# A change to a kernel

A Trainium2 kernel in raw Bass. Each change is traced through the code before it is run; then its result is given, and at the end why.

## The inputs

From the reference program:

~~~python
kernel_name = 'mk_gnn_preln_d2_gnn_r8_460af6'
~~~

The reference program's inputs, by name, type and shape:

~~~text
x: float32 [1250, 512]
src: int32 [21250]
dst: int32 [21250]
node_vec1: float32 [1250, 1]
L0_gnn_f_w1: float32 [64, 16]
L0_gnn_f_b1: float32 [16]
L0_gnn_f_w2: float32 [16, 16]
L0_gnn_f_b2: float32 [16]
L0_gnn_s1_w: float32 [4, 16, 512]
L0_gnn_s1_b: float32 [4, 512]
L0_gnn_b1_w: float32 [4, 16, 512]
L0_gnn_b1_b: float32 [4, 512]
L0_gnn_wq: float32 [4, 512, 512]
L0_gnn_bq: float32 [4, 512]
L0_gnn_wk: float32 [4, 512, 512]
L0_gnn_bk: float32 [4, 512]
L0_gnn_wv: float32 [4, 512, 512]
L0_gnn_bv: float32 [4, 512]
L0_gnn_wo: float32 [4, 512, 512]
L0_gnn_bo: float32 [4, 512]
L0_gnn_s2_w: float32 [4, 16, 512]
L0_gnn_s2_b: float32 [4, 512]
L0_gnn_b2_w: float32 [4, 16, 512]
L0_gnn_b2_b: float32 [4, 512]
L0_gnn_m_w1: float32 [4, 512, 512]
L0_gnn_m_b1: float32 [4, 512]
L0_gnn_m_w2: float32 [4, 512, 512]
L0_gnn_m_b2: float32 [4, 512]
L1_gnn_W1: float32 [512, 512]
L1_gnn_b1: float32 [512]
L1_gnn_W2: float32 [512, 512]
L1_gnn_b2: float32 [512]
~~~

## The kernel

This version passes the check below. Parts that the changes do not touch are left out, as marked.

~~~python
from contextlib import ExitStack
import concourse.bass as bass
from concourse import mybir
ALU = mybir.AluOpType
ACT = mybir.ActivationFunctionType
F32 = mybir.dt.float32
F32R = mybir.dt.float32r
F16 = mybir.dt.float16
BF16 = mybir.dt.bfloat16
I32 = mybir.dt.int32
AX_X = mybir.AxisListType.X
N = 1250
D = 512
E = 21250
# ... lines 15 to 19 left out
T = 125
NT = N // T
# ... lines 22 to 24 left out
EC = E // T
TRIO = 3
ECP = EC + TRIO
# ... lines 28 to 35 left out
COLS = [(0, 512), (512, 1024), (1024, N)]
PIECES = [(0, 4), (4, 8), (8, NT)]
AHEAD = 2
AHEAD_OF = "sb y yT yTp zC v_e ct ct_t ct_e ttr Te zB k_e Tp q_st qg wa vt".split()
LOW_ROWS = 112
def build(nc, x, src, dst, node_vec1, f_w1, f_b1, f_w2, f_b2, s1_w, s1_b, b1_w, b1_b, wq, bq, wk, bk, wv, bv,
          wo, bo, s2_w, s2_b, b2_w, b2_b, m_w1, m_b1, m_w2, m_b2, g_W1, g_b1, g_W2, g_b2, out):
    counts_dram = nc.dram_tensor("counts_scratch", [N, N], F32, kind="Internal").ap()
    q_dram = nc.dram_tensor("q_scratch", [NC, 128, KD * W], F32, kind="Internal").ap()
    bias_dram = nc.dram_tensor("edge_bias_scratch", [N, N], F32, kind="Internal").ap()
    with ExitStack() as ctx:
# ... lines 47 to 62 left out
        r_kv = region(2 * 4 * KD * N + 2 * 4 * NT * D)
        kT = place("kT", [128, 2, KD, N], F32R, r_kv)
        V = place("V", [T, 2, NT, D], F32R, r_kv + 2 * 4 * KD * N)
        pbuf = sb("pbuf", [T, 2 * N])
# ... lines 67 to 69 left out
        r_pt = region(2 * 2 * 4 * NT * W + 2 * 4 * N)
# ... lines 71 to 74 left out
        bt = place("bt", [T, 2, N], F32, r_bt)
# ... lines 76 to 93 left out
        condS = sb("condS", [KC, N], F32R)
        condc = sb("condc", [KC, W], F32R)
        ident = sb("ident", [128, 128])
# ... lines 97 to 127 left out
                cur[0] += (n * (2 if dt in (F16, BF16) else 4) + 31) // 32 * 32
                assert cur[0] <= end + 31, (name, cur[0] - start)
                return place(name, shape, dt, here)
            return pack
        kv_end = r_kv + 2 * 4 * (KD * N + NT * D)
        late = packer(r_kv, r_kv + 4 * KD * D)
        disb = late("disb", [128, N])
        ones = late("ones", [T, 128])
        behind_w1 = packer(r_kv + 4 * KD * D, r_kv + 4 * 3 * KD * D)
        behind_h = packer(r_kv + 4 * 8 * KD * D, kv_end)
        in_wmS = packer(r_kv + 4 * 3 * KD * D, r_kv + 4 * 8 * KD * D)
        counts = [place_in(f"counts{t}", [T, N]) for t, place_in in
                  enumerate([behind_w1] * 3 + [behind_h] * 3 + [in_wmS] * 4)]
        aggT = in_wmS("aggT", [128, KD, N])
        yT2 = place("yT2", [128, 2, KD, W], F32R, r_kv + 4 * 7 * KD * D)
        hs = place("hs", [T, NT, D], F32, r_wm)
        W2 = place("W2", [128, KD, D], F32, r_pt + 2 * 4 * KD * D)
        xs = place("xs", [T, 8, D], F32, r_pt + 3 * 4 * KD * D)
        late2 = packer(r_pt + 5 * 4 * KD * D, r_bt + 2 * 4 * N)
        diags = late2("diags", [T, N])
        early = packer(r_kv, kv_end)
        early2 = packer(r_bt, r_bt + 2 * 4 * N)
        embT = early2("embT", [2 * NFREQ, N])
        h1T = early("h1T", [C, N])
        oh_src = early("oh_src", [T, 2 * TRIO, N], BF16)
        oh_dst = early("oh_dst", [T, 2 * TRIO, T + 1], BF16)
        iota16 = early("iota16", [T, N], F16)
        iota_i = early("iota_i", [T, N], I32)
        zeros16 = early("zeros16", [T, D], BF16)
        edge_i = early("edge_i", [128, 4, T], I32)
        edge_f = early("edge_f", [128, 4, T])
        edgeT = early("edgeT", [T, 2, ECP])
        nb = early("nb", [2 * NFREQ, N])
        ph = early("ph", [2 * NFREQ, N])
        phr = early("phr", [2 * NFREQ, N])
        condT = early("condT", [C + 1, N])
        blocks = packer(kv_end - 4 * (4 * N + 24), kv_end)
        cblk = [blocks(f"cblk{i}", [T, NT, T]) for i in range(2)]
        ct = [blocks(f"ct{i}", [T, N])[:, :] for i in range(2)]
        in_wm = packer(r_wm, r_wm + 4 * 3 * KD * D)
        c_rows = [in_wm(f"c_rows{i}", [T, N]) for i in range(2)]
        b_rows = [in_wm(f"b_rows{i}", [T, N]) for i in range(2)]
        early3 = packer(r_qg, r_qg + 2 * 4 * KD * W)
        stats_all = early3("stats_all", [T, NT, 6])
        mv_all = early3("mv_all", [T, NT, 2])
        fw1 = early("fw1", [2 * NFREQ, C])
        fw2 = early("fw2", [C, C])
        fb = early("fb", [C, 2])
        freq_i = early("freq_i", [2 * NFREQ, 1], I32)
        freq = early("freq", [2 * NFREQ, 1])
        offs = early("offs", [2 * NFREQ, 1])
        brow = early("brow", [3 * L * KD + KD, 128])
        low_i = early("low_i", [128, NT + 1], I32)
        low = early("low", [128, NT + 1])
        mm_ = early("mm_", [128, 2, 6])
        cand = early("cand", [128, 2, 2 * NT])
        rel = early("rel", [128, 2, 2 * NT])
        red = early("red", [2 * NT, 1])
        rtab = early("rtab", [1, 6 * NT])
        tab = early("tab", [1, 3 * NT], I32)
        tab0 = early("tab0", [1, NT], I32)
        ps = ctx.enter_context(nc.psum_tensor("ps", [128, 8, 512], F32))
        psf = ps[:, :, :].rearrange("p b n -> p (b n)")
        ACC = (0, 1536)
        ps_S = psf[0:T, 0:N]
        ps_sb = ps[0:T, 0:4, :].rearrange("p (u a) n -> p u a n", u=2)
        ps_T = ps[:, 3:6, :]
        ps_yT = ps[:, 4:6, :]
        ps_q = ps[:, 6:8, :]
        CONSTS = 16
        EARLY_CONSTS = 8
        s = {}
        for name in ("x_ld edge_ld small_ld brow_ld ident consts edge_f edge_t edgeT brow_t cols emb_u emb_r emb_f emb emb_h "
                     "h1 cond_mm condT rm rel cand cand_t red red_t tab prefix tabi onehot0 onehot1 oh_used0 oh_used1 ct_mm ct ct_t ct_e "
                     "i_st c_ld0 c_ld1 bln bmask bdone bst_out0 bst_out1 cnt_out0 cnt_out1 condS0 condS lnhi lnS onesr "
                     "bn stats lnv r0 nw xn sb ysc y yTp yT condc condc_used "
                     "ldA ldLN ldO ldM ldM2 woh woS oTh q_mm q_e k_mm k_e v_mm v_e "
                     "zb zm S ttr exp dmx rden P Tp Te PV oT wo_mm zB st0 st1 qg qgh q_st q_ld khi vt vhi Thi wa_hi wa wm_hi wmS yThi hhi hraw ldG "
                     "h_mm h_e o_mm zC "
                     "g_cnt g_cnt2 g_x zx g_nb g_A g_dg g_diag g_bc g_disb g_hs_mm g_hs g_ag g_agd g_agT g_ft g_fin g_fz g_out z0 settled").split():
            s[name] = sem(name)
        block = ctx.enter_context(nc.Block())
        def rows(ap2):
            return ((0, LOW_ROWS), (LOW_ROWS, T))
        def settled(eng):
            eng.sem_inc(s["settled"], 1)
        @block.sync
        def _(sp):
            def move(to, of, name):
                for a, b in ((0, LOW_ROWS), (LOW_ROWS, T)):
                    sp.dma_start(to[a:b], of[a:b]).then_inc(s[name], 16)
            sp.dma_start(edge_i[0:128, 0, :], src[0:128 * T].rearrange("(j p) -> j p", p=T)).then_inc(s["edge_ld"], 16)
            sp.dma_start(edge_i[0:EC - 128, 1, :], src[128 * T:E].rearrange("(j p) -> j p", p=T)).then_inc(s["edge_ld"], 16)
            sp.dma_start(edge_i[0:128, 2, :], dst[0:128 * T].rearrange("(j p) -> j p", p=T)).then_inc(s["edge_ld"], 16)
            sp.dma_start(edge_i[0:EC - 128, 3, :], dst[128 * T:E].rearrange("(j p) -> j p", p=T)).then_inc(s["edge_ld"], 16)
            sp.dma_start(nb[:, :], node_vec1.rearrange("n a -> a n").to_broadcast([2 * NFREQ, N])).then_inc(s["small_ld"], 16)
            sp.dma_start(fw1[:, :], f_w1).then_inc(s["small_ld"], 16)
            sp.dma_start(fw2[:, :], f_w2).then_inc(s["small_ld"], 16)
            sp.dma_start(fb[:, 0:1], f_b1.rearrange("(c a) -> c a", a=1)).then_inc(s["small_ld"], 16)
            sp.dma_start(fb[:, 1:2], f_b2.rearrange("(c a) -> c a", a=1)).then_inc(s["small_ld"], 16)
            for i, b in enumerate((bq, bk, m_b1)):
                sp.dma_start(brow[i * L * KD:(i + 1) * L * KD, :], b.rearrange("l (k p) -> (l k) p", p=128)).then_inc(s["brow_ld"], 16)
            sp.dma_start(brow[3 * L * KD:3 * L * KD + KD, :], g_b1.rearrange("(k p) -> k p", p=128)).then_inc(s["brow_ld"], 16)
            for t in range(NT):
                move(z[:, t, :], x[t * T:(t + 1) * T, :], "x_ld")
            def load_w(slot, w, name):
                sp.dma_start(slot, w.rearrange("(k p) n -> p k n", p=128)).then_inc(s[name], 16)
            def lay(w, l):
                return w[bass.ds(l, 1)].rearrange("a k n -> (a k) n") if not isinstance(l, int) else w[l]
            def row(b, l):
                return b[bass.ds(l, 1), :] if not isinstance(l, int) else b[l:l + 1, :]
            def load_attn(l, to):
                load_w(to[:, 0], lay(wv, l), "ldA")
                load_w(to[:, 1], lay(wk, l), "ldA")
                load_w(to[:, 2], lay(wq, l), "ldA")
                sp.dma_start(bvb[:, :], row(bv, l).to_broadcast([T, D])).then_inc(s["ldA"], 16)
            def load_ln(l, sw, sbias, bw, bbias):
                for q in (0, 32, 64):
                    sp.dma_start(lnw[q:q + C, 0, :], lay(sw, l)).then_inc(s["ldLN"], 16)
                    sp.dma_start(lnw[q + C:q + C + 1, 0, :], row(sbias, l)).then_inc(s["ldLN"], 16)
                    sp.dma_start(lnw[q:q + C, 1, :], lay(bw, l)).then_inc(s["ldLN"], 16)
                    sp.dma_start(lnw[q + C:q + C + 1, 1, :], row(bbias, l)).then_inc(s["ldLN"], 16)
            def load_o(l):
                load_w(WO, lay(wo, l), "ldO")
                sp.dma_start(bob[:, :], row(bo, l).to_broadcast([T, D])).then_inc(s["ldO"], 16)
            def load_m(l):
                load_w(wm[:, 2], lay(m_w1, l), "ldM")
                sp.dma_start(b2b[:, :], row(m_b2, l).to_broadcast([T, D])).then_inc(s["ldM"], 16)
            def load_bias(g, u):
                for a, b in ((0, LOW_ROWS), (LOW_ROWS, T)):
# ... lines 258 to 267 left out
            for t in range(NT):
                sp.wait_ge(s["ct_e"], AHEAD + 3 * (t + 1))
                move(by_tile[:, :, t * T:(t + 1) * T], cblk[t % 2], f"cnt_out{t % 2}")
# ... lines 271 to 285 left out
            def layer(l, last, first=False):
                if first:
# ... lines 288 to 305 left out
                if first:
# ... lines 307 to 357 left out
        def _(pool):
# ... lines 359 to 361 left out
            for ring in range(2):
                pool.sem_inc(s[f"oh_used{ring}"], TRIO)
            g.memset(ident[:, :], 0.0).then_inc(s["ident"], 1)
            pool.wait_ge(s["ident"], 1)
            g.affine_select(out=ident[:, :], in_=ident[:, :], compare_op=ALU.not_equal, fill=1.0, base=0,
                            pattern=[[-1, 128]], channel_multiplier=1).then_inc(s["ident"], 1)
            g.iota(iota_i[:, :], pattern=[[1, N]], base=0, channel_multiplier=0).then_inc(s["consts"], 1)
# ... lines 369 to 381 left out
            g.memset(edgeT[:, :, EC:ECP], -1.0).then_inc(s["consts"], 1)
            pool.wait_ge(s["consts"], 8)
            g.memset(zeros16[:, :], 0.0).then_inc(s["consts"], 1)
# ... lines 385 to 485 left out
                    cond_chunk(2 * NC * l + c + 1, c + 1)
                    v_split(l, c)
                pool.wait_ge(s["v_mm"], NC * (l + 1))
                settled(pool)
                q_head(l * NC, 0)
                v_split(l, NC - 1)
                for h in range(1, H):
                    q_head(l * NC, h)
                split_wo(l)
                with pool.Fori(0, NC - 1) as g_:
                    G = l * NC + g_
                    for h in range(H):
                        pool.wait_ge(s["S"], UNITS * G + 2 * h + 2)
                        q_head(G + 1, h)
                    attn_bias(l, g_)
                attn_bias(l, NC - 1)
                split_ln(2 * l + 1)
                cond_chunk(2 * NC * l + NC, 0)
                mlp_bias(l, 0)
                cond_chunk(2 * NC * l + NC + 1, 1)
                for c in range(NC):
                    h_low(l, c, (0, 1))
                    if c + 2 < NC:
                        cond_chunk(2 * NC * l + NC + c + 2, c + 2)
                    elif c + 2 == NC and not last:
                        split_ln(2 * l + 2)
                        cond_chunk(2 * NC * (l + 1), 0)
                    h_low(l, c, (2, 3))
                    if c + 1 < NC:
                        mlp_bias(l, c + 1)
                    if last and c > 0:
                        add_x(c - 1)
                    if c == 1:
                        pool.wait_ge(s["wmS"], 2 * l + 2)
                    if 0 < c < 4 and not (last and c > 1):
                        split_wa(wa_raw, l + 1, c - 1, 0 if last else 3 - c, 32 if last else 64, KD)
            for i in range(2):
                pool.wait_ge(s[f"cnt_out{i}"], NT * 16)
            with pool.Fori(0, L - 1) as l:
                layer(l, False)
            layer(L - 1, True)
            add_x(NC - 1)
            g.memset(ones[:, :], 1.0).then_inc(s["onesr"], 1)
        @block.scalar
        def _(act):
            sc = nc.scalar
            act.wait_ge(s["emb_f"], 1)
            sc.activation(embT[:, :], phr[:, :], ACT.Sin, scale=6.2831850).then_inc(s["emb"], 1)
            act.wait_ge(s["consts"], CONSTS)
            act.wait_ge(s["emb_h"], 3)
            act.wait_ge(s["small_ld"], 16 * 5)
            sc.activation(h1T[:, :], psf[0:C, ACC[1]:ACC[1] + N], ACT.Silu, bias=fb[:, 0:1]).then_inc(s["h1"], 1)
            sc.preload_act_table_set("natural_log_exp_and_others")
            act.wait_ge(s["cond_mm"], 3)
            for a, b in COLS:
                sc.activation(condT[0:C, a:b], psf[0:C, ACC[1] + a:ACC[1] + b], ACT.Identity, bias=fb[:, 1:2]).then_inc(s["condT"], 1)
            def count_out(t):
                act.wait_ge(s["ct_mm"], t + 1)
                if t >= 2:
                    act.wait_ge(s["ct_t"], AHEAD + 3 * (t - 1))
                sc.activation(ct[t % 2], psf[0:T, ACC[t % 2]:ACC[t % 2] + N], ACT.Copy, accum_out=deg[:, t:t + 1]).then_inc(s["ct"], 1)
            def blocks_out(t):
                if t >= 2:
                    act.wait_ge(s[f"cnt_out{t % 2}"], 32 * (t // 2))
                for p, (a, b) in enumerate(PIECES):
                    act.wait_ge(s["ct_t"], AHEAD + (t * 3 + p + 1))
                    sc.activation(cblk[t % 2][:, a:b, :], ps_q[0:T, p % 2, 0:(b - a) * T].rearrange("p (t n) -> p t n", n=T),
                                  ACT.Copy).then_inc(s["ct_e"], 1)
            def bias_halves(i):
                act.wait_ge(s[f"c_ld{i % 2}"], 32 * (i // 2 + 1))
                if i >= 2:
                    act.wait_ge(s[f"bst_out{i % 2}"], 32 * (i // 2))
                sc.activation(b_rows[i % 2][:, :], c_rows[i % 2][:, :], ACT.Ln, bias=ln_at[:, :]).then_inc(s["bln"], 1)
                act.wait_ge(s["bln"], i + 1)
                sc.activation(c_rows[i % 2][:, :], c_rows[i % 2][:, :], ACT.Relu, bias=big[:, :], scale=-BIG).then_inc(s["bmask"], 1)
            def split_wa_hi():
                act.wait_ge(s["ldA"], 64)
                for i in (2, 1, 0):
                    sc.activation(wa[:, i, 0], wm[:, i], ACT.Copy).then_inc(s["wa_hi"], 1)
            def node_relu():
                act.wait_ge(s["i_st"], 2)
                sc.activation(dis_a[:, :], mv_all[:, :, 1], ACT.Ln, bias=eps[:, :]).then_inc(s["i_st"], 1)
                act.wait_ge(s["i_st"], 3)
                sc.activation(dis0[:, :], dis_a[:, :], ACT.Exp, scale=-0.5).then_inc(s["i_st"], 1)
                act.wait_ge(s["i_st"], 9)
                for t in range(NT):
                    sc.activation(z[:, t, :], z[:, t, :], ACT.Relu, bias=dis_b[:, t:t + 1], scale=dis[:, t:t + 1]).then_inc(s["z0"], 1)
            count_out(0)
            node_relu()
            split_wa_hi()
            for t in range(1, NT):
                count_out(t)
                blocks_out(t - 1)
            def rsqrt0(f):
                act.wait_ge(s["stats"], f + 1)
                sc.activation(lnv[:, :], mv[:, :, 1], ACT.Ln, bias=eps[:, :]).then_inc(s["lnv"], 1)
                act.wait_ge(s["lnv"], f + 1)
                sc.activation(r0[:, :], lnv[:, :], ACT.Exp, scale=-0.5).then_inc(s["r0"], 1)
            def front_relu(c):
                f = 2 * NC * L + c
                act.wait_ge(s["g_nb"], c + 1)
                act.wait_ge(s["yTp"], AHEAD + 2 * f - 2)
                for u in range(2):
                    e = sc.activation((xn if c % 2 else y)[:, u, :], z[:, 2 * c + u, :], ACT.Relu, bias=nt_a[:, u:u + 1], scale=rstd[:, u:u + 1])
                e.then_inc(s["y"], 1)
            def yT_out(f, yT=yT):
                for a in range(2):
                    act.wait_ge(s["yTp"], AHEAD + 2 * f + a + 1)
                    sc.activation(yT[:, 0, 2 * a:2 * a + 2].rearrange("p k n -> p (k n)"), ps_yT[:, a, 0:2 * W],
                                  ACT.Copy).then_inc(s["yThi"], 1)
            def q_out(l, c):
                act.wait_ge(s["q_st"], AHEAD + 16 * (l * NC + c))
                act.wait_ge(s["qg"], AHEAD + H * NC * l)
                for j in range(KD):
                    act.wait_ge(s["q_mm"], KD * (l * NC + c) + (j | 1) + 1)
                    sc.activation(qc[:, j, :], ps_q[:, j // 2, (j % 2) * W:(j % 2 + 1) * W], ACT.Identity,
                                  bias=cols[:, bass.ds(l * KD + j, 1)], scale=SCALE).then_inc(s["q_e"], 1)
            def k_out(l, c):
                for j in range(KD):
                    act.wait_ge(s["k_mm"], KD * (l * NC + c) + (j | 1) + 1)
                    sc.activation(kT[:, 0, j, bass.ds(c * W, W)], ps_yT[:, j // 2, (j % 2) * W:(j % 2 + 1) * W], ACT.Identity,
                                  bias=cols[:, bass.ds(l * KD + (L * KD + j), 1)]).then_inc(s["khi"], 1)
            def h_out(l, c):
                for j in range(KD):
                    act.wait_ge(s["h_mm"], KD * (l * NC + c) + (j | 1) + 1)
                    for o, name in ((hT[:, 0, j, :], "hhi"), (qc[:, j, :], "hraw")):
                        sc.activation(o, ps_q[:, j // 2, (j % 2) * W:(j % 2 + 1) * W], ACT.Relu,
                                      bias=cols[:, bass.ds(2 * L * KD + l * KD + j, 1)]).then_inc(s[name], 1)
            def split_m(l):
                act.wait_ge(s["ldM"], 32 * (l + 1))
                act.wait_ge(s["PV"], H * NC * (l + 1))
                sc.activation(wmS[:, 0, 0], wm[:, 2], ACT.Copy).then_inc(s["wm_hi"], 1)
                act.wait_ge(s["ldM2"], 16 * (l + 1))
                sc.activation(wmS[:, 1, 0], m2r[:, :, :], ACT.Copy).then_inc(s["wm_hi"], 1)
            def exp_unit(U, u):
                act.wait_ge(s["ttr"], AHEAD + U + 1)
                if u is not None:
                    sc.activation(P[:, u, :], P[:, u, :], ACT.Exp, bias=nmx[:, u:u + 1], scale=-1.0,
                                  accum_out=den[:, u:u + 1]).then_inc(s["exp"], 1)
            def turn_out(U, h, u):
                for i, (a, b) in enumerate(PIECES):
                    act.wait_ge(s["Tp"], AHEAD + 3 * U + i + 1)
                    sc.activation(PT[:, h % 2, 0, a:b, u * T:(u + 1) * T],
                                  ps_T[0:T, i, 0:(b - a) * T].rearrange("p (t n) -> p t n", n=T), ACT.Copy).then_inc(s["Thi"], 1)
            def attn_out(G, h):
                act.wait_ge(s["PV"], H * G + h + 1)
                sc.activation(outTg[:, h, :], ps_q[:, h % 2, 0:W], ACT.Copy).then_inc(s["oTh"], 1)
# ... lines 633 to 636 left out
            def attn_first(G, before):
                unit(G, 0, False)
                if before:
# ... lines 640 to 648 left out
            def degrees():
                act.wait_ge(s["g_dg"], 1)
                sc.activation(dis_a[:, :], dis_b[:, :], ACT.Ln).then_inc(s["g_dg"], 1)
                act.wait_ge(s["g_dg"], 2)
                sc.activation(dis0[:, :], dis_a[:, :], ACT.Exp, scale=-0.5).then_inc(s["g_dg"], 1)
            def layer(l, last, first=False):
                f = 2 * NC * l
                if first:
# ... lines 657 to 672 left out
                if first:
# ... lines 674 to 709 left out
            for c in range(NC):
# ... lines 711 to 715 left out
                for u in range(2):
                    act.wait_ge(s["g_hs_mm"], 2 * c + u + 1)
                    sc.activation(hs[:, 2 * c + u, :], ps_q[0:T, u, :], ACT.Copy, scale=dis[:, 2 * c + u:2 * c + u + 1]).then_inc(s["g_hs"], 1)
            for j in range(KD):
                for p, (a, b) in enumerate(COLS):
                    act.wait_ge(s["g_agd"], 3 * j + p + 1)
                    sc.activation(aggT[:, j, a:b], aggT[:, j, a:b], ACT.Relu,
                                  bias=cols[:, 3 * L * KD + j:3 * L * KD + j + 1]).then_inc(s["g_agT"], 1)
        @block.vector
        def _(dve):
            v = nc.vector
            dve.wait_ge(s["edge_ld"], 16 * 4)
            for i, r in ((0, 128), (1, EC - 128), (2, 128), (3, EC - 128)):
# ... lines 729 to 736 left out
            for hf, r in ((0, 128), (1, EC - 128)):
# ... lines 738 to 743 left out
            for hf, r in ((0, 128), (1, EC - 128)):
# ... lines 745 to 748 left out
            for hf, r in ((0, 128), (1, EC - 128)):
# ... lines 750 to 753 left out
            for hf, r in ((0, 128), (1, EC - 128)):
# ... lines 755 to 758 left out
            v.tensor_copy(edgeT[:, :, 0:EC], ps[0:T, 7, 0:2 * EC].rearrange("p (a e) -> p a e", a=2)).then_inc(s["edgeT"], 1)
            dve.wait_ge(s["cand_t"], 1)
            v.tensor_reduce(red[:, :], ps[0:2 * NT, 5, 0:EC], AX_X, ALU.max).then_inc(s["red"], 1)
            dve.wait_ge(s["red_t"], 1)
            n_tab = [0]
            def tab_step(ins):
                n_tab[0] += 1
                ins.then_inc(s["tab"], 1)
                dve.wait_ge(s["tab"], n_tab[0])
# ... lines 768 to 772 left out
            tab_step(v.tensor_scalar(tab[:, 0:NT], R[2], float(ECP - TRIO), None, ALU.min))
            tab_step(v.tensor_scalar(R[1], R[4], 1.0 / TRIO, 1.0 / TRIO, ALU.mult, ALU.add))
            tab_step(v.tensor_scalar(R[5], R[1], MAGIC, -MAGIC, ALU.add, ALU.add))
            tab_step(v.tensor_copy(tab[:, NT:2 * NT], R[5]))
# ... lines 777 to 779 left out
            v.tensor_copy(tab[:, 2 * NT:3 * NT], R[0]).then_inc(s["tabi"], 1)
# ... lines 781 to 783 left out
            def one_hots(t):
                ring = t % 2
                first = dve.value_load(tab[0:1, t:t + 1], min_val=0, max_val=ECP - TRIO)
                trios = dve.value_load(tab[0:1, NT + t:NT + t + 1], min_val=1, max_val=EC // TRIO + 1)
                before = dve.value_load(tab[0:1, 2 * NT + t:2 * NT + t + 1], min_val=0, max_val=(EC // TRIO + 1) * NT)
                with dve.Fori(0, trios) as i:
                    used = dve.snap((before + i) * TRIO)
                    chunk0 = dve.snap((first + i * TRIO).with_bounds(min_val=0, max_val=ECP - TRIO))
                    for b in range(TRIO):
                        slot = ring * TRIO + b
                        dve.wait_ge(s[f"oh_used{ring}"], used + (b + 1))
                        v.tensor_scalar(oh_dst[:, slot, 0:T], iota16[:, t * T:(t + 1) * T],
                                        edgeT[:, 1, bass.ds(chunk0 + b, 1)], None, ALU.is_equal)
                        v.tensor_scalar(oh_src[:, slot, :], iota16[:, :], edgeT[:, 0, bass.ds(chunk0 + b, 1)], None,
                                        ALU.is_equal).then_inc(s[f"onehot{ring}"], 1)
# ... lines 799 to 912 left out
            def v_out(l, c):
# ... lines 914 to 916 left out
                for u in range(2):
                    v.tensor_tensor(ztmp[:, u, :], ps_q[0:T, u, :], bvb[:, :], ALU.add).then_inc(s["vt"], 1)
            def score_max(G, U, u, first):
                dve.wait_ge(s["S"], U + 1)
                dve.wait_ge(s[f"st{u}"], 32 * (G + 1))
                if not first:
# ... lines 923 to 933 left out
            def turn_low(U, h, u):
                for i, (a, b) in enumerate(PIECES):
# ... lines 936 to 939 left out
            def out_low(G, h):
                dve.wait_ge(s["oTh"], H * G + h + 1)
                v.tensor_tensor(outTl[:, h, :], ps_q[:, h % 2, 0:W], outTg[:, h, :].bitcast(F32), ALU.subtract).then_inc(s["oT"], 1)
            def attn_add(l, g_):
                G = l * NC + g_
                for u in range(2):
                    dve.wait_ge(s["zb"], 2 * G + u + 1)
                    dve.wait_ge(s["wo_mm"], 2 * G + u + 1)
                    v.tensor_tensor(tile_of(g_, u), ps_q[0:T, u, :], tile_of(g_, u), ALU.add).then_inc(s["zB"], 1)
            def mlp_add(l, c):
                a = l * NC + c
                for u in range(2):
                    dve.wait_ge(s["zm"], 2 * a + u + 1)
                    dve.wait_ge(s["o_mm"], 2 * a + u + 1)
                    v.tensor_tensor(tile_of(c, u), ps_q[0:T, u, :], tile_of(c, u), ALU.add).then_inc(s["zC"], 1)
# ... lines 955 to 963 left out
            def attn_first(l, g_, before):
                for k in range(2):
                    unit(l * NC + g_, k, False)
                    if before and k == 0:
                        out_low(l * NC + g_ - 1, H - 1)
                if before:
# ... lines 970 to 1001 left out
            def layer(l, last, first=False):
# ... lines 1003 to 1005 left out
                if first:
# ... lines 1007 to 1015 left out
                if first:
# ... lines 1017 to 1052 left out
                    front_stats(f2 + NC, 0)
                    front_norm(f2 + NC, 0)
                    front_mod(f2 + NC)
                mlp_add(l, NC - 1)
            dve.wait_ge(s["z0"], NT)
            front_stats(0, 0)
            front_norm(0, 0)
            front_mod(0)
            yT_low(0)
            layer(0, False, True)
            with dve.Fori(1, L - 1) as l:
                layer(l, False)
            layer(L - 1, True)
            fg = 2 * NC * L
            dve.wait_ge(s["zC"], AHEAD + fg)
            for c in range(1, NC):
                if c + 1 < NC:
                    front_relu(c + 1)
                yT_low(fg + c, yT2 if c % 2 else yT)
                if c == 1:
                    for t in range(NT):
                        e = v.tensor_scalar(diags[:, t * T:(t + 1) * T], ident[0:T, 0:T], dis[:, t:t + 1], None, ALU.mult)
                    e.then_inc(s["g_diag"], 1)
            dve.wait_ge(s["g_cnt"], 32 * 6)
            dve.wait_ge(s["g_cnt2"], 32 * 4)
            for t in range(NT):
                e = v.tensor_tensor(counts[t][:, t * T:(t + 1) * T], counts[t][:, t * T:(t + 1) * T], ident[0:T, 0:T], ALU.add)
            e.then_inc(s["g_A"], 1)
            dve.wait_ge(s["wa"], AHEAD + 3 * L + 1)
            dve.wait_ge(s["g_bc"], 1)
            v.tensor_copy(disb[:, :], psf[:, 1536:1536 + N]).then_inc(s["g_disb"], 1)
            dve.wait_ge(s["g_disb"], 1)
            for j in range(KD):
                o = 1536 * (j % 2)
                for p, (a, b) in enumerate(COLS):
                    dve.wait_ge(s["g_ag"], 3 * j + p + 1)
                    v.tensor_tensor(aggT[:, j, a:b], psf[:, o + a:o + b], disb[:, a:b], ALU.mult).then_inc(s["g_agd"], 1)
            for t in range(NT):
                dve.wait_ge(s["g_hs_mm"], NT + t + 1)
                v.tensor_scalar(hs[:, t, :], ps_q[0:T, t % 2, :], dis[:, t:t + 1], None, ALU.mult).then_inc(s["g_hs"], 1)
            for t in range(NT):
                dve.wait_ge(s["g_ft"], t + 1)
                v.scalar_tensor_tensor(out=ztmp[:, t % 2, :], in0=ps[0:T, t % 2, :], scalar=dis[:, t:t + 1], in1=bvb[:, :],
                                       op0=ALU.mult, op1=ALU.add).then_inc(s["g_fin"], 1)
                dve.wait_ge(s["g_fin"], t + 1)
                v.tensor_tensor(z[:, t, :], z[:, t, :], ztmp[:, t % 2, :], ALU.add).then_inc(s["g_fz"], 1)
        @block.tensor
        def _(pe):
            mm = nc.tensor.matmul
            turn = nc.tensor.transpose
            pe.wait_ge(s["ident"], 2)
            pe.wait_ge(s["edge_f"], 1)
            off = 0
            for i, r in ((0, 128), (1, EC - 128), (2, 128), (3, EC - 128)):
                e = turn(ps[0:T, 7, off:off + r], edge_f[0:r, i, :], ident[0:r, 0:r])
                off += r
            e.then_inc(s["edge_t"], 1)
            pe.wait_ge(s["brow_ld"], 16 * 4)
            nb_ = 3 * L * KD + KD
            turn(ps[:, 6, 0:nb_], brow[:, :], ident[0:nb_, 0:nb_]).then_inc(s["brow_t"], 1)
            pe.wait_ge(s["cand"], 1)
            turn(ps[0:2 * NT, 5, 0:128], cand[:, 0, :], ident[:, :])
# ... lines 1115 to 1128 stand in the diff
                        slot = ring * TRIO + q
                        pe.wait_ge(s[f"onehot{ring}"], done + (q + 1))
                        for a, b in COLS:
# ... lines 1132 to 1151 stand in the diff
                mm(psf[0:C, ACC[1] + a:ACC[1] + b], fw1[:, :], embT[:, a:b], start=True, stop=True).then_inc(s["emb_h"], 1)
            pe.wait_ge(s["h1"], 1)
            for a, b in COLS:
                mm(psf[0:C, ACC[1] + a:ACC[1] + b], fw2[:, :], h1T[:, a:b], start=True, stop=True).then_inc(s["cond_mm"], 1)
            pe.wait_ge(s["condT"], 3)
# ... lines 1157 to 1164 stand in the diff
                return e
            def scale_bias(f, i):
                pe.wait_ge(s["condc"], f + 1)
                pe.wait_ge(s["lnS"], i + 1)
                pe.wait_ge(s["y"], AHEAD + f)
                for u in range(2):
                    for a in range(2):
                        e = mm(ps_sb[:, u, a, :], condc[:, u * T:(u + 1) * T], lnS[:, a, :], start=True, stop=True)
                e.then_inc(s["sb"], 1)
            def turn_y(f, k_e=None, y=y):
                pe.wait_ge(s["y"], AHEAD + f + 1)
                pe.wait_ge(s["yT"], AHEAD + 2 * f)
                if k_e is not None:
                    pe.wait_ge(s["k_e"], AHEAD + k_e)
                for k in range(KD):
                    for u in range(2):
                        o = (k % 2) * W + u * T
                        e = turn(ps_yT[:, k // 2, o:o + T], y[:, u, k * 128:(k + 1) * 128], ident[0:T, 0:T])
                    if k % 2:
                        e.then_inc(s["yTp"], 1)
            def features(out_banks, w, rhs, name, f=None, free=None):
                for j in range(KD):
                    if free is not None and j % 2 == 0:
                        pe.wait_ge(s[free[0]], AHEAD + free[1] - 1 + j // 2)
                    for k in range(KD):
                        if f is not None and j == 0 and k % 2 == 0:
                            pe.wait_ge(s["yT"], AHEAD + 2 * f + k // 2 + 1)
                        e = product(out_banks[:, j // 2, (j % 2) * W:(j % 2 + 1) * W], lambda i: w[:, i, k, j * 128:(j + 1) * 128],
                                    lambda i: rhs[:, i, k, :], k == 0, k == KD - 1)
                    e.then_inc(s[name], 1)
            def nodes(u, lhs, w, blocks=None):
                for k in range(KD):
                    if blocks is not None:
                        pe.wait_ge(s["h_e"], blocks + k + 1)
                    e = product(ps_q[0:T, u, :], lambda i: lhs[:, i, k, u * T:(u + 1) * T], lambda i: w[:, i, k, :],
                                k == 0, k == KD - 1)
                return e
            def project(l, c, more):
                a, f = l * NC + c, 2 * NC * l + c
                pe.wait_ge(s["wa"], AHEAD + 3 * l + 1)
                features(ps_q, WQ, yT, "q_mm", f, ("vt", 2 * a))
                pe.wait_ge(s["wa"], AHEAD + 3 * l + 2)
                features(ps_yT, WK, yT, "k_mm")
                if more:
                    scale_bias(f + 1, 2 * l)
                pe.wait_ge(s["q_e"], KD * (a + 1))
                pe.wait_ge(s["wa"], AHEAD + 3 * (l + 1))
                for u in range(2):
                    e = nodes(u, yT, WV)
                e.then_inc(s["v_mm"], 1)
                if more:
                    turn_y(f + 1, KD * (a + 1))
            def mlp(l, c, next_norm):
                a, f = l * NC + c, 2 * NC * l + NC + c
                pe.wait_ge(s["wmS"], 2 * l + 1)
                features(ps_q, wmS[:, 0], yT, "h_mm", f, ("zC", 2 * a))
                if next_norm is not None:
                    scale_bias(f + 1, next_norm)
                pe.wait_ge(s["hraw"], KD * a + 2)
                pe.wait_ge(s["wmS"], 2 * l + 2)
                nodes(0, hT, wmS[:, 1], KD * a).then_inc(s["o_mm"], 1)
                turn_y(f + 1)
                pe.wait_ge(s["hraw"], KD * (a + 1))
                nodes(1, hT, wmS[:, 1]).then_inc(s["o_mm"], 1)
            def scores(G, U, h, u):
                pe.wait_ge(s["qg"], AHEAD + (H * G + h + 1))
                pe.wait_ge(s["ttr"], AHEAD + U)
                for a, b in COLS:
                    e = product(psf[0:T, a:b], lambda i: qg[:, i, h, u * T:(u + 1) * T], lambda i: kT[:, i, h, a:b], True, True)
                e.then_inc(s["S"], 1)
            def turn_probs(U, u):
                pe.wait_ge(s["P"], U + 1)
                pe.wait_ge(s["Te"], AHEAD + 3 * U)
                for p, (a, b) in enumerate(PIECES):
                    for m in range(a, b):
                        e = turn(ps_T[0:T, p, (m - a) * T:(m - a + 1) * T], P[:, u, m * T:(m + 1) * T], ident[0:T, 0:T])
                    e.then_inc(s["Tp"], 1)
            def attend(G, h, part):
                ms = (range(0, NT // 2), range(NT // 2, NT), range(NT))[part]
                if part != 1:
                    pe.wait_ge(s["Te"], AHEAD + 3 * UNITS * G + 3 * (2 * h + 2))
                    if h < 2:
                        pe.wait_ge(s["zB"], AHEAD + 2 * G)
                    else:
                        pe.wait_ge(s["oT"], H * G + h - 1)
                for m in ms:
                    e = product(ps_q[:, h % 2, 0:W], lambda i: V[:, i, m, h * DH:(h + 1) * DH], lambda i: PT[:, h % 2, i, m, :],
                                m == 0, m == NT - 1)
                if part != 0:
                    e.then_inc(s["PV"], 1)
            def unit(G, k, last):
                n = k + 2
                if n < UNITS or not last:
                    scores(G + n // UNITS, UNITS * G + n, n % UNITS // 2, n % 2)
                turn_probs(UNITS * G + k, k % 2)
            def attn_first(G, before):
                for k in range(2):
                    unit(G, k, False)
                    if before and k == 0:
                        attend(G - 1, H - 1, 2)
                    elif before:
                        attn_project(G - 1)
            def attn_rest(G, last):
                for k in range(2, UNITS):
                    unit(G, k, last)
                    attend(G, k // 2 - 1, k % 2)
            def attn_project(G):
                pe.wait_ge(s["oT"], H * (G + 1))
                for u in range(2):
                    for k in range(KD):
                        e = product(ps_q[0:T, u, :], lambda i: (outTg, outTl)[i][:, k, u * T:(u + 1) * T], lambda i: WOS[:, 1 - i, k, :],
                                    k == 0, k == KD - 1)
                    e.then_inc(s["wo_mm"], 1)
            def layer(l, last):
                pe.wait_ge(s["zC"], AHEAD + 2 * NC * l)
                settled(pe)
                with pe.Fori(0, NC - 1) as c:
                    project(l, c, True)
                project(l, NC - 1, False)
                pe.wait_ge(s["k_e"], AHEAD + KD * NC * (l + 1))
                for u in range(2):
                    scores(l * NC, UNITS * NC * l + u, 0, u)
                pe.wait_ge(s["v_e"], AHEAD + 2 * NC * (l + 1))
                settled(pe)
                attn_first(l * NC, False)
                pe.wait_ge(s["woS"], l + 1)
                settled(pe)
                with pe.Fori(0, NC - 1) as g_:
                    attn_rest(l * NC + g_, False)
                    attn_first(l * NC + g_ + 1, True)
                attn_rest(l * NC + NC - 1, True)
                pe.wait_ge(s["ttr"], AHEAD + UNITS * NC * (l + 1))
                pe.wait_ge(s["Te"], AHEAD + 3 * UNITS * NC * (l + 1))
                scale_bias(2 * NC * l + NC, 2 * l + 1)
                attend(l * NC + NC - 1, H - 1, 2)
                attn_project(l * NC + NC - 1)
                turn_y(2 * NC * l + NC)
                pe.wait_ge(s["zB"], AHEAD + 2 * NC * (l + 1))
                settled(pe)
                with pe.Fori(0, NC - 1) as c:
                    mlp(l, c, 2 * l + 1)
# ... lines 1306 to 1312 stand in the diff
                layer(l, False)
            layer(L - 1, True)
            fg = 2 * NC * L
            pe.wait_ge(s["wa"], AHEAD + 3 * L + 1)
            pe.wait_ge(s["zC"], AHEAD + 2 * NC * L)
            for c in range(NC):
                if c + 1 < NC:
                    turn_y(fg + c + 1, None, y if c % 2 else xn)
                pe.wait_ge(s["yT"], AHEAD + 2 * (fg + c + 1))
                for u in range(2):
                    if c > 0:
                        pe.wait_ge(s["g_hs"], 2 * c - 1 + u)
                    nodes(u, yT2 if c % 2 else yT, WV).then_inc(s["g_hs_mm"], 1)
            pe.wait_ge(s["g_diag"], 1)
            pe.wait_ge(s["onesr"], 1)
            for a, b in COLS:
                e = mm(psf[:, 1536 + a:1536 + b], ones[:, :], diags[:, a:b], start=True, stop=True)
            e.then_inc(s["g_bc"], 1)
            pe.wait_ge(s["g_A"], 1)
            pe.wait_ge(s["g_hs"], NT)
            for j in range(KD):
                if j == 1:
                    pe.wait_ge(s["g_disb"], 1)
                o = 1536 * (j % 2)
                for p, (a, b) in enumerate(COLS):
                    if j >= 2:
                        pe.wait_ge(s["g_agd"], 3 * (j - 2) + p + 1)
                    for m in range(NT):
                        e = mm(psf[:, o + a:o + b], hs[:, m, j * 128:(j + 1) * 128], counts[m][:, a:b],
                               start=(m == 0), stop=(m == NT - 1))
                    e.then_inc(s["g_ag"], 1)
            pe.wait_ge(s["g_agT"], 3 * (KD - 1) + 1)
            pe.wait_ge(s["ldG"], 16)
            for t in range(NT):
                if t >= 2:
                    pe.wait_ge(s["g_hs"], NT + t - 1)
                if t == 4:
                    pe.wait_ge(s["g_agT"], 3 * (KD - 1) + 2)
                if t == 8:
                    pe.wait_ge(s["g_agT"], 3 * KD)
                for k in range(KD):
                    e = mm(ps_q[0:T, t % 2, :], aggT[:, k, t * T:(t + 1) * T], W2[:, k, :], start=(k == 0), stop=(k == KD - 1))
                e.then_inc(s["g_hs_mm"], 1)
            pe.wait_ge(s["g_hs"], 2 * NT)
            for t in range(NT):
                if t >= 2:
                    pe.wait_ge(s["g_fin"], t - 1)
                for m in range(NT):
                    e = mm(ps[0:T, t % 2, :], counts[m][:, t * T:(t + 1) * T], hs[:, m, :], start=(m == 0), stop=(m == NT - 1))
                e.then_inc(s["g_ft"], 1)
_P = "L0_gnn_"
_INS = ["x", "src", "dst", "node_vec1"] + [_P + n for n in (
    "f_w1 f_b1 f_w2 f_b2 s1_w s1_b b1_w b1_b wq bq wk bk wv bv wo bo s2_w s2_b b2_w b2_b m_w1 m_b1 m_w2 m_b2").split()] + [
    "L1_gnn_W1", "L1_gnn_b1", "L1_gnn_W2", "L1_gnn_b2"]
def kernel(**inputs):
    import numpy as _np
    import concourse.bacc as _bacc
    from concourse import mybir as _mybir
    from concourse.bass_utils import run_bass_kernel_spmd as _run
    nc = _bacc.Bacc("TRN2", target_bir_lowering=False, num_devices=1, dynamic_dma_scratch_size=1024)
    arrays, args = {}, []
    for name in _INS:
        a = _np.ascontiguousarray(inputs[name])
        arrays[f"in_{name}_dram"] = a
        args.append(nc.dram_tensor(f"in_{name}_dram", a.shape, _mybir.dt.from_np(a.dtype), kind="ExternalInput").ap())
    args.append(nc.dram_tensor("out_0_dram", (N, D), F32, kind="ExternalOutput").ap())
# ... lines 1379 to 1381 left out
~~~

## The check

Each version is built for the chip and then run in the instruction-level simulator with its race detector on. The run must end, and the outputs must be finite and agree with the reference within bounds. A version can fail by a data race, a semaphore race, a deadlock, NaN or inf, wrong values, a read of memory that it has not written, or a refusal by the build. The simulator fills memory that was never written with NaN and refuses most reads of bytes that still belong to an earlier tile.

## Change 1, to the kernel above

~~~diff
--- before.py
+++ after.py
@@ -1115,14 +1115,17 @@
             turn(ps[0:2 * NT, 5, 128:EC], cand[0:EC - 128, 1, :], ident[0:EC - 128, 0:EC - 128]).then_inc(s["cand_t"], 1)
             pe.wait_ge(s["red"], 1)
             turn(ps[0:1, 5, 256:256 + 2 * NT], red[:, 0:1], ident[0:2 * NT, 0:2 * NT]).then_inc(s["red_t"], 1)
-            def count_tile(t):
-                ring, o = t % 2, ACC[t % 2]
-                trios = pe.value_load(tab[0:1, NT + t:NT + t + 1], min_val=1, max_val=EC // TRIO + 1)
-                before = pe.value_load(tab[0:1, 2 * NT + t:2 * NT + t + 1], min_val=0, max_val=(EC // TRIO + 1) * NT)
+            def trips(t):
+                return (pe.value_load(tab[0:1, NT + t:NT + t + 1], min_val=1, max_val=EC // TRIO + 1),
+                        pe.value_load(tab[0:1, 2 * NT + t:2 * NT + t + 1], min_val=0, max_val=(EC // TRIO + 1) * NT))
+            def open_counts(t):
                 if t >= 2:
                     pe.wait_ge(s["ct"], AHEAD + t - 1)
                 for a, b in COLS:
-                    mm(psf[0:T, o + a:o + b], zeros16[:, 0:T], zeros16[:, 0:b - a], start=True, stop=False, skip_group_check=True)
+                    mm(psf[0:T, ACC[t % 2] + a:ACC[t % 2] + b], zeros16[:, 0:T], zeros16[:, 0:b - a], start=True, stop=False,
+                       skip_group_check=True)
+            def count_tile(t, trios, before):
+                ring, o = t % 2, ACC[t % 2]
                 with pe.Fori(0, trios) as i:
                     done = pe.snap((before + i) * TRIO)
                     for q in range(TRIO):
@@ -1132,20 +1135,25 @@
                             e = mm(psf[0:T, o + a:o + b], oh_dst[:, slot, 0:T], oh_src[:, slot, a:b], start=False, stop=False,
                                    skip_group_check=True)
                         e.then_inc(s[f"oh_used{ring}"], 1)
+                following = trips(t + 1) if t + 1 < NT else None
                 for a, b in COLS:
-                    e = mm(psf[0:T, o + a:o + b], zeros16[:, 0:T], zeros16[:, 0:b - a], start=False, stop=True, skip_group_check=True)
+                    e = mm(psf[0:T, o + a:o + a + 2], zeros16[:, 0:T], zeros16[:, 0:2], start=False, stop=True, skip_group_check=True)
                 e.then_inc(s["ct_mm"], 1)
-            def turn_counts(t):
-                pe.wait_ge(s["ct"], AHEAD + t + 1)
-                for p, (a, b) in enumerate(PIECES):
-                    if p != 1:
-                        pe.wait_ge(s["ct_e"], AHEAD + 3 * t + p // 2)
-                    for m in range(a, b):
-                        e = turn(ps_q[0:T, p % 2, (m - a) * T:(m - a + 1) * T], ct[t % 2][:, m * T:(m + 1) * T], ident[0:T, 0:T])
-                    e.then_inc(s["ct_t"], 1)
+                return following
+            def turn_counts(t, p):
+                a, b = PIECES[p]
+                if p == 0:
+                    pe.wait_ge(s["ct"], AHEAD + t + 1)
+                if p != 1:
+                    pe.wait_ge(s["ct_e"], AHEAD + 3 * t + p // 2)
+                for m in range(a, b):
+                    e = turn(ps_q[0:T, p % 2, (m - a) * T:(m - a + 1) * T], ct[t % 2][:, m * T:(m + 1) * T], ident[0:T, 0:T])
+                e.then_inc(s["ct_t"], 1)
             pe.wait_ge(s["tabi"], 1)
             pe.wait_ge(s["consts"], EARLY_CONSTS + 1)
-            count_tile(0)
+            first = trips(0)
+            open_counts(0)
+            following = count_tile(0, *first)
             pe.wait_ge(s["emb"], 1)
             pe.wait_ge(s["small_ld"], 16 * 5)
             for a, b in COLS:
@@ -1157,8 +1165,13 @@
             pe.wait_ge(s["cols"], 1)
             pe.wait_ge(s["edgeT"], 1)
             for t in range(1, NT):
-                count_tile(t)
-                turn_counts(t - 1)
+                open_counts(t)
+                if t >= 2:
+                    turn_counts(t - 2, 2)
+                following = count_tile(t, *following)
+                for p in range(2):
+                    turn_counts(t - 1, p)
+            turn_counts(NT - 2, 2)
             def product(out_, lhs, rhs, start, stop):
                 for i, (a, b) in enumerate(((0, 0), (0, 1), (1, 0))):
                     e = mm(out_, lhs(a), rhs(b), start=start and i == 0, stop=stop and i == 2)
@@ -1306,7 +1319,8 @@
                 mlp(l, NC - 1, None if last else 2 * l + 2)
             pe.wait_ge(s["ct"], AHEAD + NT)
             scale_bias(0, 0)
-            turn_counts(NT - 1)
+            for p in range(3):
+                turn_counts(NT - 1, p)
             turn_y(0)
             pe.wait_ge(s["ct_e"], AHEAD + 3 * NT)
             with pe.Fori(0, L - 1) as l:
~~~

### Trace

1. The diff, hunk by hunk.
   - `count_tile(t)` is divided. `trips(t)` reads two words of `tab` into PE registers, `open_counts(t)` waits on `ct` and writes the opening zeros to `ACC[t % 2]`, and `count_tile(t, trios, before)` keeps the loop.
   - After the loop, `following = trips(t + 1)` is loaded. The closing zero matmul shrinks from `b - a` columns to 2 columns in each of three banks. `ct_mm` stays on the last one.
   - `turn_counts(t)` becomes `turn_counts(t, p)`, one piece per call, with `ct`, `ct_e`, `ct_t`, `ps_q` banks 6 and 7, and `ct[t % 2]`.
   - The first call becomes `trips(0)`, `open_counts(0)`, `count_tile(0, *first)`.
   - The loop over t moves piece 2 of tile t-2 between opening and counting tile t, with `turn_counts(NT - 2, 2)` after the loop.
   - At the end, the three pieces of tile 9 run in a Python loop.

2. Order of `ct_t` increments. At t=1: open 1, count 1, turns (0,0), (0,1). At t=2: open 2, turn (0,2), count 2, turns (1,0), (1,1). At t=5: open 5, turn (3,2), count 5, (4,0), (4,1). At t=9: open 9, turn (7,2), count 9, (8,0), (8,1); then (8,2), and later (9,0), (9,1), (9,2). The sequence of pieces is therefore unchanged, 30 in all, and count n of `ct_t` still means the same piece.

3. Can the opening zeros overwrite an accumulator that ScalarE still reads? `open_counts(t)` holds `pe.wait_ge(s["ct"], AHEAD + t - 1)`. `ct` starts at AHEAD=2 through `AHEAD_OF`, and `count_out(t)` adds one. At t=2 the wait is 3, meaning tile 0 has been copied out of `ACC[0]`. At t=9 the wait is 10, meaning tiles 0 to 7 are out, tile 7 being the last user of `ACC[1]`. For t=1 there is no `ct` wait, but banks 3 to 5 were last used by the conditioning network, and `pe.wait_ge(s["condT"], 3)` precedes the loop. For t=0 banks 0 to 2 are opened after `tabi` and `consts`, as the hunk keeps both waits ahead. The accumulator closes.

4. `ps_q` hazards. Piece 2 uses bank 6, like piece 0. Its wait `AHEAD + 3 * t + p // 2` with p=2 is AHEAD+3t+1, so piece 0 of that tile is out of bank 6. Piece 0 of tile t waits for AHEAD+3t, so all three pieces of tile t-1 are out. Piece 1 has no wait of its own, but piece 0 of the same tile, earlier on PE, has already met AHEAD+3t, which includes the previous bank 7 copy. For tile 0, AHEAD+0 is met at once, but the earlier contents of bank 6 and 7 are covered by `cols` and `edgeT`, both awaited before the loop. No same-bank overlap of PE and ScalarE arises.

5. Buffer `ct[t % 2]`: `count_out(t)` rewrites it after `ct_t >= AHEAD + 3 * (t - 1)`. At t=2 that is 5: three turns of tile 0, including the delayed (0,2). At t=9 it is 26: tiles 0 to 7. Turns read `ct[t % 2]` after `ct >= AHEAD + t + 1`, checked at p=0; pieces 1 and 2 follow on the same engine. Reads and rewrite are ordered.

6. Does delaying piece 2 create a cycle? For t=2, ScalarE `count_out(2)` needs `ct_mm` 3 and `ct_t` 5. PE gives (0,2) before count 2, after `ct_e >= 3`. ScalarE reaches that by `count_out(1)` (needs `ct_mm` 2, already given at iteration 1) and then piece 0 of `blocks_out(0)` (needs `ct_t` 3, given by (0,0)). ScalarE next blocks on piece 2 at `ct_t` 5, which PE issues after that very `ct_e` 3. Then (1,0) waits `ct_e >= 5`, given by `blocks_out(0)` whole.
   At t=9: (7,2) waits `ct_e` 24, piece 0 of `blocks_out(7)`, which follows `count_out(8)` with `ct_mm` 9 already given. After the loop, (8,2) waits 27, piece 0 of `blocks_out(8)`, which follows `count_out(9)`; that needs `ct_mm` 10 and `ct_t` 26, both given. No cycle.
   `node_relu` and `split_wa_hi` precede `count_out(1)` on ScalarE, and the VectorE producers of `node_relu` are left out. Still, (0,2) was already required before count 2 in the old order. The only swap is opening 2 ahead of (0,2), and its wait, `ct >= 3`, was already met by (0,0). No new requirement reaches the left-out code.

7. The registers. `trips(0)` sits after `tabi`, which is signalled by the last write to `tab`; `trips(t + 1)` comes later on the same engine. `following` is fetched after the loop over `trios` ends, so the values of tile t are no longer needed. Between that load and the next `Fori` lie only straight matmuls, transposes and waits. `following` is None only after t=9, and nothing unpacks it afterwards. `before` is the same word as earlier, so `done + (q + 1)` waits the same counts of `onehot{ring}`. Indices stay within `tab`: 2*10+9=29 of 30 columns.

8. The narrowed closing matmul. Does a column outside the 2 lose anything? Opening with `start=True` covers 512, 512 and 226 columns in three separate banks, clearing the bits in each bank, writing zeros and setting the bits over all the columns. The loop then adds over the full widths. The closing product is 0 times 0 with `start=False`, so columns a and a+1 gain zero. The Trainium skill, on its PSUM page, gives `last_mm` no observable hardware effect, so values do not depend on how wide the closing write is.
   Does a group remain open for the builder or simulator? Every bank of the tile still gets a matmul with `stop=True`, and `skip_group_check=True` is on each matmul of the group. A per-column tracking of the stop flag is not shown by any printed line; the bank is the unit that the skill uses for the clearing.
   Operand limits: the output is 2 fp32 columns at 0, 512 and 1024, each inside one bank; `zeros16[:, 0:2]` is written by the memset covered by `consts`. Stationary `zeros16[:, 0:T]` is unchanged.

9. Is the `ct_mm` signal early for columns no closing matmul writes? The increment sits on the third closing matmul. The Trainium skill on TensorE states that matmuls start and complete in program order, so every accumulating matmul has landed before `ct_mm`. `count_out` can read all 1250 columns. The `oh_used` increments stay on the accumulating matmuls, so slot reuse by VectorE is unchanged.

10. Interleaved groups. Turn (t-2,2) runs while `ACC[t % 2]` is open. It writes bank 6; the open group is in banks 0 to 2 or 3 to 5. The clearing of a transpose's bits is confined to its own bank, so the zeros in the accumulator keep their bits. This suspicion closes on `ps_q = ps[:, 6:8, :]`.

11. The tail. `turn_counts(NT - 2, 2)` precedes `scale_bias(0, 0)`, still behind `ct >= AHEAD + NT`, so banks 0 to 3 are free. The three pieces of tile 9 follow with waits 29 for p=0 and 30 for p=2, and `ct_e >= AHEAD + 3 * NT` closes them.

12. Weighing. No certain fault was found. The riskiest new access is the full-width read of the accumulator after a 2-column closing write; it closes on `e.then_inc(s["ct_mm"], 1)` with in-order matmul completion and on the opening and adding matmuls covering every column. The remaining doubt is how the simulator treats the stop flag on columns it does not cover. The forecast is a pass.

Verdict before the run: it passes the check (chance of passing: 88 in 100).

### Result

The version passed the check. It also gave the right result on a Trainium2 chip.

## Why change 1 passed

A near version failed with a data race:

~~~text
PsumBankConflict: PSUM bank conflict (core 0): Activation READ(ps) and the earlier PE WRITE(ps) both use PSUM bank 2, partitions 0-31, and nothing orders them: the earlier instruction is PE instruction #147 and engine Activation is only synchronized with PE instructions through #144.
Prior Instruction I-7749 :  PE Matmult out=[dt.float32@ps_set+1024:[[4096, 125], [1, 226]]] in=[dt.bfloat16@zeros16_121_set:[[512, 125], [1, 226]], dt.bfloat16@zeros16_121_set:[[512, 125], [1, 125]]] start_tensor_calc=True stop_tensor_calc=False tile_size=(128, 128) tile_position=(0, 0) 
[cut]
~~~

From that version to this one (the hunks that bear on the fault; 2 others are left out):

~~~diff
--- before.py
+++ after.py
@@ -191,7 +191,4 @@
         ACC = (0, 1536)
         ps_S = psf[0:T, 0:N]
-        def ps_turned(t, p):
-            a, b = PIECES[p]
-            return ps_q[0:T, p, 0:(b - a) * T] if p < 2 else psf[0:T, ACC[t % 2] + N:ACC[t % 2] + N + (b - a) * T]
         ps_sb = ps[0:T, 0:4, :].rearrange("p (u a) n -> p u a n", u=2)
         ps_T = ps[:, 3:6, :]
@@ -553,5 +550,5 @@
                 for p, (a, b) in enumerate(PIECES):
                     act.wait_ge(s["ct_t"], AHEAD + (t * 3 + p + 1))
-                    sc.activation(cblk[t % 2][:, a:b, :], ps_turned(t, p).rearrange("p (t n) -> p t n", n=T),
+                    sc.activation(cblk[t % 2][:, a:b, :], ps_q[0:T, p % 2, 0:(b - a) * T].rearrange("p (t n) -> p t n", n=T),
                                   ACT.Copy).then_inc(s["ct_e"], 1)
             def bias_halves(i):
@@ -1122,10 +1119,12 @@
                 return (pe.value_load(tab[0:1, NT + t:NT + t + 1], min_val=1, max_val=EC // TRIO + 1),
                         pe.value_load(tab[0:1, 2 * NT + t:2 * NT + t + 1], min_val=0, max_val=(EC // TRIO + 1) * NT))
-            def count_tile(t, trios, before):
-                ring, o = t % 2, ACC[t % 2]
+            def open_counts(t):
                 if t >= 2:
                     pe.wait_ge(s["ct"], AHEAD + t - 1)
                 for a, b in COLS:
-                    mm(psf[0:T, o + a:o + b], zeros16[:, 0:T], zeros16[:, 0:b - a], start=True, stop=False, skip_group_check=True)
+                    mm(psf[0:T, ACC[t % 2] + a:ACC[t % 2] + b], zeros16[:, 0:T], zeros16[:, 0:b - a], start=True, stop=False,
+                       skip_group_check=True)
+            def count_tile(t, trios, before):
+                ring, o = t % 2, ACC[t % 2]
                 with pe.Fori(0, trios) as i:
                     done = pe.snap((before + i) * TRIO)
@@ -1142,15 +1141,18 @@
                 e.then_inc(s["ct_mm"], 1)
                 return following
-            def turn_counts(t):
-                pe.wait_ge(s["ct"], AHEAD + t + 1)
-                for p, (a, b) in enumerate(PIECES):
-                    if p == 0:
-                        pe.wait_ge(s["ct_e"], AHEAD + 3 * t)
-                    for m in range(a, b):
-                        e = turn(ps_turned(t, p)[:, (m - a) * T:(m - a + 1) * T], ct[t % 2][:, m * T:(m + 1) * T], ident[0:T, 0:T])
-                    e.then_inc(s["ct_t"], 1)
+            def turn_counts(t, p):
+                a, b = PIECES[p]
+                if p == 0:
+                    pe.wait_ge(s["ct"], AHEAD + t + 1)
+                if p != 1:
+                    pe.wait_ge(s["ct_e"], AHEAD + 3 * t + p // 2)
+                for m in range(a, b):
+                    e = turn(ps_q[0:T, p % 2, (m - a) * T:(m - a + 1) * T], ct[t % 2][:, m * T:(m + 1) * T], ident[0:T, 0:T])
+                e.then_inc(s["ct_t"], 1)
             pe.wait_ge(s["tabi"], 1)
             pe.wait_ge(s["consts"], EARLY_CONSTS + 1)
-            following = count_tile(0, *trips(0))
+            first = trips(0)
+            open_counts(0)
+            following = count_tile(0, *first)
             pe.wait_ge(s["emb"], 1)
             pe.wait_ge(s["small_ld"], 16 * 5)
~~~

The risk is PE writing a PSUM bank while ScalarE still copies a turned piece out of it. `blocks_out` reads `ps_q[0:T, p % 2, ...]`, banks 6 and 7, which `open_counts` never writes (banks 0 to 2 and 3 to 5). Reuse inside `ps_q` is held by `pe.wait_ge(s["ct_e"], AHEAD + 3 * t + p // 2)`. Piece 2 waits for piece 0 to leave bank 6. Piece 1 is covered by the wait of piece 0 of its own tile.

The near version put piece 2 at `ACC[t % 2] + N`. For even tiles that is columns 1250 to 1499, in bank 2. Its opening matmul writes columns 1024 to 1249 of the same bank and waits only for `ct`, which shows that `count_out` has read the counts, not that `blocks_out` has read the piece. The message names that write: `ps_set+1024`, 226 wide, `start_tensor_calc=True`. ScalarE is synchronized through #144, likely the last transpose of piece 2. #147 is then the third opening matmul, and the pair is likely tile 0's piece 2 against the opening of tile 2.

The columns are disjoint. The rule, in the message and on the PSUM skill page, goes by bank and quadrant.

The trace in hindsight. The forecast was right. Steps 3, 4 and 10 decided it: the accumulators and the turned pieces lie in separate banks, each with its own wait. Recounted: `ct` waits 3 and 10, `ct_t` waits 5 and 26, `ct_e` waits 3, 5, 24, 27, 29 and 30, 30 pieces in all. The result settles step 12's doubt about the narrowed stop matmul and step 6's doubt about a cycle. Steps 3 to 6 and 11 rest on left-out lines that raise the `AHEAD_OF` semaphores by `AHEAD`; step 6 also leans on partly unseen VectorE producers.

To carry over. When turned pieces or opening matmuls are moved between PSUM banks, check for each bank that the next PE write waits for the last ScalarE read of that bank, even where the columns are disjoint. A semaphore that shows only an earlier read does not count.
